# Where the SP queue waits for the stores to `in2` while it streams strips into the first convolution

A Trainium2 kernel in raw Bass, reviewed for correctness before it was run.

## The reference

~~~python
import numpy as np
import jax
import jax.numpy as jnp
def _softmax(x, axis=-1):
    return jax.nn.softmax(x, axis=axis)
def _gelu(x):
    return jax.nn.gelu(x, approximate=True)
def _silu(x):
    return jax.nn.silu(x)
def _sigmoid(x):
    return jax.nn.sigmoid(x)
def _layernorm(x, axis=-1, eps=1e-5):
    m = jnp.mean(x, axis=axis, keepdims=True)
    v = jnp.var(x, axis=axis, keepdims=True)
    return (x - m) / jnp.sqrt(v + eps)
def _scatter_add(tgt, idx, src, axis=0):
    return tgt.at[idx].add(src)
def _segment_sum(src, seg, n):
    return jax.ops.segment_sum(src, seg, n)
kernel_name = 'mk_conv_preact_d4_conv_nchw16_449c52'
def setup_inputs(seed: int = 0):
    np.random.seed(seed)
    _w = jnp.asarray
    def _rec_inputs():
        import jax
        import jax.numpy as jnp
        _gk = jax.random.key(seed)
        x = -0.000125 + 0.9999 * jax.random.normal(jax.random.fold_in(_gk, 1), (8, 16, 512, 512), jnp.float32)
        return x
    x = _rec_inputs()
    def _L0_conv_setup():
        import jax, jax.numpy as jnp
        import numpy as np
        from jax import lax
        K = 3
        P = 1
        _CONV_PAD = K - 1 - P
        def _rconv(a, w):
            return lax.conv_general_dilated(a, w, window_strides=(1, 1), padding=[(_CONV_PAD, _CONV_PAD), (_CONV_PAD, _CONV_PAD)], dimension_numbers=('NCHW', 'OIHW', 'NCHW'))
        key = jax.random.key(seed)
        k1, k2, k3, k4, k5 = jax.random.split(key, 5)
        N, C_IN, C_OUT, H, W = (8, 16, 16, 512, 512)
        x = jax.random.normal(k1, (N, C_IN, H, W), dtype=jnp.float32)
        scale = 1.0 / np.sqrt(C_IN * K * K)
        w_real = jax.random.normal(k2, (C_IN, C_OUT, K, K), dtype=jnp.float32) * scale
        w_imag = jax.random.normal(k3, (C_IN, C_OUT, K, K), dtype=jnp.float32) * scale
        b_real = jax.random.normal(k4, (C_OUT,), dtype=jnp.float32) * scale
        b_imag = jax.random.normal(k5, (C_OUT,), dtype=jnp.float32) * scale
        return {'x': x, 'w_real': w_real, 'w_imag': w_imag, 'b_real': b_real, 'b_imag': b_imag}
    _L0_conv_all = _L0_conv_setup()
    _L0_conv_in = {k: v for k, v in _L0_conv_all.items() if k in ('w_real', 'w_imag', 'b_real', 'b_imag', )}
    del _L0_conv_all
    def _L1_conv_setup():
        import jax, jax.numpy as jnp
        import numpy as np
        key = jax.random.key(seed)
        uvs = jax.random.normal(key, (16, 16, 512, 256), dtype=jnp.float32)
        return {'uvs': uvs}
    _L1_conv_all = _L1_conv_setup()
    _L1_conv_in = {k: v for k, v in _L1_conv_all.items() if k in ()}
    del _L1_conv_all
    def _L2_conv_setup():
        import jax, jax.numpy as jnp
        import numpy as np
        B, CIN, COUT, H, W_ = (8, 16, 16, 1024, 1024)
        KH = KW = 3
        PH = PW = 1
        key = jax.random.key(seed)
        kx, kw = jax.random.split(key)
        x = jax.random.normal(kx, (B, CIN, H, W_), dtype=jnp.float32)
        Wt = jax.random.normal(kw, (COUT, CIN, KH, KW), dtype=jnp.float32) * 0.1
        return {'x': x, 'W': Wt}
    _L2_conv_all = _L2_conv_setup()
    _L2_conv_in = {k: v for k, v in _L2_conv_all.items() if k in ('W', )}
    del _L2_conv_all
    def _L3_conv_setup():
        import jax, jax.numpy as jnp
        import numpy as np
        from jax import lax
        C_OUT, C_IN, KH, KW = (16, 16, 3, 3)
        STRIDE = (1, 1)
        PADDING = ((1, 1), (1, 1))
        DILATION = (1, 1)
        key = jax.random.key(seed)
        kx, kw = jax.random.split(key)
        x = jax.random.normal(kx, (8, C_IN, 512, 512), dtype=jnp.float32)
        weight = jax.random.normal(kw, (C_OUT, C_IN * KH * KW), dtype=jnp.float32) * 0.1
        return {'x': x, 'weight': weight}
    _L3_conv_all = _L3_conv_setup()
    _L3_conv_in = {k: v for k, v in _L3_conv_all.items() if k in ('weight', )}
    del _L3_conv_all
    return {
        "x": x,
        "L0_conv_w_real": _L0_conv_in["w_real"],
        "L0_conv_w_imag": _L0_conv_in["w_imag"],
        "L0_conv_b_real": _L0_conv_in["b_real"],
        "L0_conv_b_imag": _L0_conv_in["b_imag"],
        "L2_conv_W": _L2_conv_in["W"],
        "L3_conv_weight": _L3_conv_in["weight"],
    }
def reference(x, L0_conv_w_real, L0_conv_w_imag, L0_conv_b_real, L0_conv_b_imag, L2_conv_W, L3_conv_weight):
    import jax
    import jax.numpy as jnp
    def _L0_conv_ref(x, w_real, w_imag, b_real, b_imag):
        import jax, jax.numpy as jnp
        import numpy as np
        from jax import lax
        K = 3
        P = 1
        _CONV_PAD = K - 1 - P
        def _rconv(a, w):
            return lax.conv_general_dilated(a, w, window_strides=(1, 1), padding=[(_CONV_PAD, _CONV_PAD), (_CONV_PAD, _CONV_PAD)], dimension_numbers=('NCHW', 'OIHW', 'NCHW'))
        X = jnp.fft.rfftn(x, axes=(-2, -1), norm='backward')
        Xr, Xi = (jnp.real(X), jnp.imag(X))
        wr = jnp.transpose(jnp.flip(w_real, axis=(-2, -1)), (1, 0, 2, 3))
        wi = jnp.transpose(jnp.flip(w_imag, axis=(-2, -1)), (1, 0, 2, 3))
        Yr = _rconv(Xr, wr) - _rconv(Xi, wi) + b_real[:, None, None]
        Yi = _rconv(Xr, wi) + _rconv(Xi, wr) + b_imag[:, None, None]
        Y = lax.complex(Yr, Yi)
        return jnp.fft.irfftn(Y, axes=(-2, -1), norm='backward')
    def _L1_conv_ref(uvs):
        import jax, jax.numpy as jnp
        import numpy as np
        u, v = jnp.split(uvs, 2, axis=1)
        left_gate = jax.nn.relu(jnp.sign(jnp.einsum('bkmd,bkd->bkm', u, v.sum(axis=2))))[..., None]
        right_gate = jax.nn.relu(jnp.sign(jnp.einsum('bknd,bkd->bkn', v, u.sum(axis=2))))[..., None]
        return jnp.concatenate([left_gate * u, right_gate * v], axis=1)
    def _L2_conv_ref(x, W):
        import jax, jax.numpy as jnp
        import numpy as np
        B, CIN, COUT, H, W_ = (8, 16, 16, 1024, 1024)
        KH = KW = 3
        PH = PW = 1
        return jax.lax.conv_general_dilated(x, W, window_strides=(1, 1), padding=((PH, PH), (PW, PW)), dimension_numbers=('NCHW', 'OIHW', 'NCHW'))
    def _L3_conv_ref(x, weight):
        import jax, jax.numpy as jnp
        import numpy as np
        from jax import lax
        C_OUT, C_IN, KH, KW = (16, 16, 3, 3)
        STRIDE = (1, 1)
        PADDING = ((1, 1), (1, 1))
        DILATION = (1, 1)
        w = weight.reshape(C_OUT, C_IN, KH, KW)
        out = lax.conv_general_dilated(x, w, window_strides=STRIDE, padding=PADDING, rhs_dilation=DILATION, dimension_numbers=('NCHW', 'OIHW', 'NCHW'), feature_group_count=1)
        return out
    def _gn(v, G=8, eps=1e-5):
        B_, C_, H_, W_ = v.shape
        g = v.reshape(B_, G, C_ // G, H_, W_)
        m = jnp.mean(g, axis=(2, 3, 4), keepdims=True)
        s = jnp.var(g, axis=(2, 3, 4), keepdims=True)
        return ((g - m) / jnp.sqrt(s + eps)).reshape(v.shape)
    def _ln_c(v, eps=1e-6):
        m = jnp.mean(v, axis=1, keepdims=True)
        s = jnp.var(v, axis=1, keepdims=True)
        return (v - m) / jnp.sqrt(s + eps)
    def _ln_t(v, eps=1e-5):
        m = jnp.mean(v, axis=-1, keepdims=True)
        s = jnp.var(v, axis=-1, keepdims=True)
        return (v - m) / jnp.sqrt(s + eps)
    def _to_tokens(v):
        B_, C_, H_, W_ = v.shape
        return v.reshape(B_, C_, H_ * W_).transpose(0, 2, 1)
    def _from_tokens(t, like):
        B_, C_, H_, W_ = like.shape
        return t.transpose(0, 2, 1).reshape(B_, C_, H_, W_)
    x = x + _L0_conv_ref(_gn(x), L0_conv_w_real, L0_conv_w_imag, L0_conv_b_real, L0_conv_b_imag)
    x = x + _L1_conv_ref(_gn(x))
    x = x + _L2_conv_ref(_gn(x), L2_conv_W)
    x = x + _L3_conv_ref(_gn(x), L3_conv_weight)
    return x
_drawn_inputs = setup_inputs
def setup_inputs(seed=0):
    import zlib
    import numpy as np
    out = dict(_drawn_inputs(seed))
    spreads = {}
    factors = {'L0_conv_b_real': 200.0, 'L0_conv_b_imag': 200.0}
    for name, (base, spread) in spreads.items():
        noise = np.random.default_rng([zlib.crc32(name.encode()), seed]).standard_normal(out[name].shape)
        drawn = base * np.exp(spread * noise) if base else spread * noise
        out[name] = jnp.asarray(drawn.astype(out[name].dtype))
    for name, factor in factors.items():
        out[name] = (out[name] * factor).astype(out[name].dtype)
    return out
~~~

## The kernel before

This version passed the check below.

Parts that the change does not touch are left out, as marked.

~~~python
from contextlib import ExitStack
import numpy as np
import concourse.bass as bass
from concourse import mybir
F32 = mybir.dt.float32
ALU = mybir.AluOpType
ACT = mybir.ActivationFunctionType
AX_X = mybir.AxisListType.X
B, C, N = 8, 16, 512
P = 128
HP = P // 2
ROWS = 8
STRIPS = N // ROWS
UNROLL = 4
TILES = 4
TM = P // TILES
EPS = 1e-5
HALF = N // 2
NG = 24
HW_ = HALF + NG
AHEAD = 4 * UNROLL
COUTS = 4
SLOTS = 4
DOT_CREDIT = 1
MIXED_CREDIT = 3
CONV_CREDIT = 4
A_CREDIT = 4
AXB, AXC, AXS = 0, 1, 2
ZR = 96
UR = 80
def tables():
# ... lines 32 to 34 left out
    split = np.concatenate([n[::2], n[1::2]])
    t = n[None, :] - n[:, None]
    odd = t % 2 != 0
    hil = np.where(odd, (2.0 / N) / np.tan(np.where(odd, np.pi * t / N, 1.0)), 0.0)
# ... lines 39 to 60 left out
        row_out = ROWS * s + 4 * half + r4
        for k, f in enumerate((cos, sin, np.ones(N))):
            strip[s, C * k + ch, p] = f[row_out]
        strip[s, 64 + ch, p] = row_out == 0
        for gg in range(2):
            row = ROWS * s + 4 * gg + r4
            strip[s, :, P + 2 * gg] = cos[row]
            strip[s, :, P + 2 * gg + 1] = sin[row]
        row_in = ROWS * s + 4 * (1 - half) + r4
        for k, f in enumerate((np.ones(N), cos, sin)):
            strip[s, p, P + 4 + 32 * k + ch] = f[row_in] / N
    grp = ch // 2
    zc = np.arange(ZR) % 32
    dst = [grp, (p % 32) // 4, np.where(zc < C, zc // 2, -1), (grp + 4) % 8]
    scale = 1.0 / (2 * N * N)
    gsel = np.concatenate([(grp[:, None] == d[None, :]) * scale for d in dst], 1)
    partner = (ch[:, None] == (ch[None, :] + 8) % 16).astype(float)
    eye_mix = np.zeros((P, 2, 3, HP))
    for gg in range(2):
        for c in range(HP):
            eye_mix[HP * gg + c, gg, AXS, c] = 1.0
    eye_conv = np.zeros((P, 4, TM))
    for r in range(2):
        for c in range(C):
            eye_conv[32 * (r + 1) + 2 * c, 1, C * r + c] = 1.0
            eye_conv[32 * (r + 1) + 2 * c + 1, 2, C * r + c] = 1.0
    small = np.zeros((P, 1))
    small[:C, 0] = 1.0
    bias_rows = np.zeros((P, 2, N))
    bias_rows[64:64 + C, 0] = (split == 0)
    bias_rows[64:64 + C, 1] = -hil[0][split]
    f = lambda a: np.ascontiguousarray(a, dtype=np.float32)
    return {
        "t_eye": f(np.eye(P)), "t_hil": f(hil_t), "t_fix": f(mean_fix), "t_trig": f(trig_cols),
        "t_strip": f(strip), "t_gsel": f(gsel), "t_partner": f(partner),
        "t_eye_mix": f(eye_mix), "t_eye_conv": f(eye_conv), "t_small": f(small), "t_bias": f(bias_rows),
    }
def placed(w_real, w_imag, b_real, b_imag, w2, w3):
    w = np.stack([w_real, w_imag])[:, :, :, ::-1, ::-1]
    w = w.transpose(1, 3, 4, 0, 2)
    mix = np.zeros((P, 3, 3, 2, HP), np.float32)
    uw = np.zeros((ZR, 3, 3, 2, C), np.float32)
    for c in range(C):
        for half in range(2):
            for r in range(4):
                mix[HP * half + C * r + c, :, :, :, C * r:C * r + C] = w[c]
        for k in range(3):
            uw[32 * k + c] = w[c]
    bias = np.zeros((P, 2), np.float32)
    bias[64:64 + C, 0] = b_real
    bias[64:64 + C, 1] = b_imag
    taps = (((1, 0),), ((0, 1), (1, 2)), ((0, 0), (1, 1)), ((0, 2),))
    convs = np.zeros((P, 2, 4, TM), np.float32)
    for l, wt in enumerate((w2, w3.reshape(C, C, 3, 3))):
        for m, pairs in enumerate(taps):
            for q, kw in pairs:
                for r in range(2):
                    for kh in range(3):
                        r0 = 32 * (r + kh) + q
                        convs[r0:r0 + 32:2, l, m, C * r:C * r + C] = wt[:, :, kh, kw].T
    return {"w_mix": mix, "w_u": uw, "w_bias": bias, "w_conv": convs}
class Steps:
    def __init__(self, eng, sem, base):
        self.eng, self.sem, self.base, self.n = eng, sem, base, 0
    def did(self, ins):
        ins.then_inc(self.sem, 1)
        self.n += 1
    def settle(self):
        self.eng.wait_ge(self.sem, self.base + self.n)
    def then(self, ins):
        self.did(ins)
        self.settle()
DVE_B = 15
MOMENTS = 5
DVE_PREPS = 95
def program(nc, x, t_eye, t_hil, t_fix, t_trig, t_strip, t_gsel, t_partner, t_eye_mix,
            t_eye_conv, t_small, t_bias, w_mix, w_u, w_bias, w_conv, out):
    with ExitStack() as ctx:
        def sb(name, *shape):
            return ctx.enter_context(nc.sbuf_tensor(name, list(shape), F32))
        def sem(name):
            return ctx.enter_context(nc.semaphore(name))
        in2 = nc.dram_tensor("in2", [N + 2, C, N], F32).ap()
        in3 = nc.dram_tensor("in3", [N + 2, C, N], F32).ap()
        ps = ctx.enter_context(nc.psum_tensor("ps", [P, 8, 512], F32))
        BT, BH, BP, BE, BM = 0, 1, 3, 6, 7
        eye = sb("eye", P, P)
        hil = sb("hil", P, 4, HW_)
        fix = sb("fix", P, NG)
        trig = sb("trig", P, 2, N)
        gsel = sb("gsel", P, 128 + 128 + ZR + 128)
        partner = sb("partner", P, P)
        small = sb("small", P, 1)
        bias_w = sb("bias_w", P, 2)
        mix_base = sb("mix_base", P, 3, 2, 3, HP)
        mix_s = sb("mix_s", P, 3, 2, 3, HP)
        eye_mix = sb("eye_mix", P, 2, 3, HP)
        u_base = sb("u_base", ZR, 6, 48)
        conv_w = sb("conv_w", P, 2, 4, TM)
        conv_eye = sb("conv_eye", P, 4, TM)
        conv_s = sb("conv_s", P, 4, TM)
        x1 = sb("x1", P, STRIPS, N)
        xin = sb("xin", P, UNROLL, N)
        cout = xin
        strip = sb("strip", P, UNROLL, P + 4)
        tt = sb("tt", P, UNROLL, ZR)
        shared = sb("shared", P, SLOTS * TILES * (HALF + 2))
        stack = shared[:, 0:4 * N].rearrange("p (b g w) -> p b g w", b=2, g=2)
        cin = shared[:].rearrange("p (k t w) -> p k t w", k=SLOTS, t=TILES)
        xt = sb("xt", P, 4, P)
        wst = sb("wst", P, 2, 2, 3, HP)
        gp = sb("gp", P, 2, NG)
        gt = sb("gt", P, NG)
        gst = sb("gst", P, 2, 2, 12)
        ev_e = sb("ev_e", P, 2, 6)
        work = sb("work", P, 5, N)
        vc, vs, vy, junk, acc = (work[:, k, :] for k in range(5))
        colv = vs
        u = sb("u", P, N)
        zt = sb("zt", P, 4, ZR)
        cols = sb("cols", P, 8, STRIPS)
        vec = sb("vec", P, 32)
        red = sb("red", P, UNROLL)
        s_const = sem("constants_loaded")
        s_setup = sem("setup_steps")
        s_based = sem("setup_done")
        s_pool = sem("pool_zeroed")
        a_loaded = [sem(f"a_loaded{k}") for k in range(UNROLL)]
        a_squared, a_summed, a_projected = sem("a_squared"), sem("a_summed"), sem("a_projected")
        d_prep, v_var, a_root = sem("dve_prep_steps"), sem("var_ready"), sem("root_ready")
        p_stat, p_zt, p_zin, p_zh, p_u = sem("pe_stat"), sem("pe_zt"), sem("pe_zin"), sem("pe_zh"), sem("pe_u")
        v_sums0, v_zt, v_scaled, v_z, v_u = sem("sums0"), sem("zt_ready"), sem("mix_scaled"), sem("z_ready"), sem("u_ready")
        x_loaded = [sem(f"x_loaded{k}") for k in range(UNROLL)]
        turned, xt_ready, h_done, h_ready = sem("turned"), sem("xt_ready"), sem("h_done"), sem("h_ready")
        g_taken, g_ready, w_ready, e_done = sem("g_taken"), sem("g_ready"), sem("w_ready"), sem("e_done")
        pc_done, ps_done, mixed = sem("pc_done"), sem("ps_done"), sem("mixed")
        b_steps, y_done, y_squared, y_added = sem("b_steps"), sem("y_done"), sem("y_squared"), sem("y_added")
        acc_zero = sem("acc_zeroed")
        v_sums1, p_stat1, v_colv = sem("sums1"), sem("pe_stat1"), sem("colv_ready")
        dotted, dots_kept = sem("dotted"), sem("dots_kept")
        v_sums2, p_stat2, v_conv2 = sem("sums2"), sem("pe_stat2"), sem("conv2_weights")
        gated, v_gates = sem("gated"), sem("gates_ready")
        in2_stored = [sem(f"in2_stored{k}") for k in range(2)]
        c_loaded = [sem(f"c_loaded{k}") for k in range(SLOTS)]
        c_stored = [sem(f"c_stored{k}") for k in range(COUTS)]
        v_zero, pad2_stored = sem("zeroed"), sem("pad_rows2_stored")
        v_pad3, pad3_stored = sem("pad3_ready"), sem("pad_rows3_stored")
        convolved, evicted, c_squared, c_reduced = sem("convolved"), sem("evicted"), sem("c_squared"), sem("c_reduced")
        v_sums3, p_stat3, v_conv3, p_bias3, v_bias3 = sem("sums3"), sem("pe_stat3"), sem("conv3_weights"), sem("pe_bias3"), sem("bias3")
        block = ctx.enter_context(nc.Block())
        MEAN, RS, NEGM, VAR, MZ, MEANP, SV, BIAS3 = 0, 1, 2, 3, 5, 6, 7, 9
        ST, ST1, CM, ZV = 12, 14, 16, 20
        def v1(k, p0=0, p1=P):
            return vec[p0:p1, k:k + 1]
        assert STRIPS % UNROLL == 0 and UNROLL % SLOTS == 0 and UNROLL % COUTS == 0
        G_OUT, G_CIN, G_Z, G_PART = (0, 128), (128, 256), (256, 256 + ZR), (256 + ZR, 384 + ZR)
        split_in = lambda a: a.rearrange("p (w q) -> p q w", q=2)
        halves = lambda a: a.rearrange("p (q w) -> p q w", q=2)
        @block.sync
        def _(sp):
            for dst, src in ((eye[:], t_eye), (hil[:], t_hil), (fix[:], t_fix), (trig[:], t_trig),
                             (gsel[:], t_gsel), (conv_w[:], w_conv), (conv_eye[:], t_eye_conv), (partner[:], t_partner),
                             (small[:], t_small), (bias_w[:], w_bias), (eye_mix[:], t_eye_mix),
                             (x1[:, 0:3, :].rearrange("p a b -> p (a b)")[:, 0:1152], w_mix.rearrange("p a b c d -> p (a b c d)")),
                             (x1[0:ZR, 3:4, 0:288].rearrange("p a b -> p (a b)"), w_u.rearrange("p a b c d -> p (a b c d)")),
                             (x1[:, 4:6, :], t_bias)):
                sp.dma_start(dst, src).then_inc(s_const, 16)
            def load_x(i, s, slot, dst, loaded):
                for g in range(2):
                    src = x[i].rearrange("c (s g r) w -> s g r c w", g=2, r=4)[s, g]
                    sp.dma_start(dst[HP * (1 - g):HP * (2 - g), slot, :], src).then_inc(loaded[slot], 16)
            sp.wait_ge(v_zero, 1)
            for row in (0, N + 1):
                sp.dma_start(in2[row], acc[0:C, :]).then_inc(pad2_stored, 16)
            with sp.Fori(0, B) as i:
                with sp.Fori(0, STRIPS // UNROLL) as j:
                    for k in range(UNROLL):
                        s = j * UNROLL + k
                        t = i * STRIPS + s
                        sp.wait_ge(c_stored[k], i * (2 * 16 // COUTS * STRIPS))
                        sp.wait_ge(a_squared, t + 1)
                        sp.wait_ge(a_summed, t + 1)
                        sp.wait_ge(a_projected, t + 1)
                        load_x(i, s, k, xin, a_loaded)
                        sp.dma_start(tt[:, k, :], t_strip[s][:, P + 4:P + 4 + ZR]).then_inc(a_loaded[k], 16)
                with sp.Fori(0, STRIPS // UNROLL) as j:
                    for k in range(UNROLL):
                        s = j * UNROLL + k
                        t = i * STRIPS + s
                        sp.wait_ge(a_squared, i * STRIPS + STRIPS + A_CREDIT)
                        sp.wait_ge(a_summed, i * STRIPS + STRIPS + A_CREDIT)
                        sp.wait_ge(a_projected, i * STRIPS + STRIPS + A_CREDIT)
                        sp.wait_ge(mixed, t + 1 - UNROLL + MIXED_CREDIT)
                        load_x(i, s, k, xin, x_loaded)
                        sp.dma_start(strip[:, k, :], t_strip[s][:, 0:P + 4]).then_inc(x_loaded[k], 16)
                G = STRIPS // UNROLL
                def store(g, e):
                    sp.wait_ge(gated, i * STRIPS + g * UNROLL + UNROLL)
                    dst = in2[1:N + 1].rearrange("(a s r) c w -> a (r c) s w", r=ROWS, s=UNROLL)
                    sp.dma_start(dst[g], x1[:, bass.ds(g * UNROLL, UNROLL), :]).then_inc(in2_stored[e], 16)
                def load(ph, s, k):
                    slot = k % SLOTS
                    src = (in2, in3)[ph]
                    views = [src[2 * h:2 * h + ((N - 2 * h + 2) // ROWS) * ROWS].rearrange(
                        "(s a r) c (q w) -> s (r c q) a w", a=2, r=4, q=2) for h in range(2)]
                    sp.wait_ge(pad2_stored if ph == 0 else pad3_stored, 32 if ph == 0 else (i + 1) * 32)
                    sp.wait_ge(v_conv2 if ph == 0 else v_conv3, i + 1)
                    sp.wait_ge(convolved, (i * 2 + ph) * STRIPS + s + 1 - SLOTS + CONV_CREDIT)
                    for h in range(2):
                        sp.dma_start(cin[:, slot].rearrange("p (a h) w -> p h a w", h=2)[:, h, :, 1:HALF + 1],
                                     views[h][s]).then_inc(c_loaded[slot], 16)
                def load_group(jj, e, store_next=True, last=False):
                    g = jj * 2 + e
                    h0 = i * (G // 2) + jj
                    known = (lambda v: v) if type(jj) is int else sp.snap
                    g2 = known(g + 2)
                    strips = [known(g * UNROLL + k) for k in range(UNROLL)]
                    sp.wait_ge(in2_stored[e], h0 * 16 + 16)
                    if store_next:
                        store(g2, e)
                    for k in range(UNROLL):
                        if k == UNROLL - 1 and not last:
                            sp.wait_ge(in2_stored[1 - e], (h0 + e) * 16 + 16)
                        load(0, strips[k], k)
                store(0, 0)
                store(1, 1)
                with sp.Fori(0, G // 2 - 1) as jj:
                    for e in range(2):
                        load_group(jj, e)
                load_group(G // 2 - 1, 0, False)
                load_group(G // 2 - 1, 1, False, True)
                for k in range(COUTS):
                    sp.wait_ge(c_stored[k], (i * 2 + 1) * (16 // COUTS * STRIPS))
                sp.wait_ge(v_pad3, i + 1)
                for row in (0, N + 1):
                    sp.dma_start(in3[row], vy[0:C, :]).then_inc(pad3_stored, 16)
                with sp.Fori(0, STRIPS // UNROLL) as j:
                    for k in range(UNROLL):
                        load(1, j * UNROLL + k, k)
            for k in range(COUTS):
                sp.wait_ge(c_stored[k], B * 2 * (16 // COUTS) * STRIPS)
        @block.gpsimd
        def _(pool):
            nc.gpsimd.memset(u[:], 0.0).then_inc(s_pool, 1)
            nc.gpsimd.memset(u_base[:], 0.0).then_inc(s_pool, 1)
            with pool.Fori(0, B) as i:
                with pool.Fori(0, STRIPS) as s:
                    t = i * STRIPS + s
                    pool.wait_ge(acc_zero, i + 1)
                    pool.wait_ge(y_done, t + 1)
                    pool.wait_ge(y_added, t)
                    nc.gpsimd.tensor_tensor(acc, acc, x1[:, bass.ds(s, 1), :].rearrange("p a w -> p (a w)"), ALU.add).then_inc(y_added, 1)
        @block.scalar
        def _(act):
            act.sem_inc(a_squared, A_CREDIT)
            act.sem_inc(evicted, CONV_CREDIT)
            with act.Fori(0, B) as i:
                with act.Fori(0, STRIPS // UNROLL) as j:
                    for k in range(UNROLL):
                        s = j * UNROLL + k
                        t = i * STRIPS + s
                        act.wait_ge(a_loaded[k], (i * (STRIPS // UNROLL) + j + 1) * 48)
                        act.wait_ge(a_squared, t + A_CREDIT)
                        nc.scalar.activation(junk, xin[:, k, :], ACT.Square,
                                             accum_out=cols[:, 1, bass.ds(s, 1)]).then_inc(a_squared, 1)
                def root(n, dst, p1=P):
                    act.wait_ge(v_var, i * MOMENTS + n + 1)
                    nc.scalar.activation(v1(dst + 1, 0, p1), v1(dst + 3, 0, p1), ACT.Sqrt).then_inc(a_root, 1)
                root(0, 0)
                root(1, ZV, ZR)
                act.wait_ge(v_scaled, i + 1)
                def bring(t, loads, k):
                    act.wait_ge(x_loaded[k], loads * 48)
                    act.wait_ge(mixed, t - 1 + MIXED_CREDIT)
                    b = k % 2
                    nc.scalar.activation(halves(stack[0:HP, b, 0, :]), split_in(xin[HP:P, k, :]), ACT.Identity,
                                         bias=v1(NEGM, HP, P))
                    nc.scalar.activation(halves(stack[HP:P, b, 1, :]), split_in(xin[0:HP, k, :]), ACT.Identity,
                                         bias=v1(NEGM, 0, HP))
                    act.wait_ge(turned, t + 1)
                    act.wait_ge(h_done, t)
                    nc.scalar.activation(xt[:].rearrange("p a b -> p (a b)"), ps[:, BT, :], ACT.Identity).then_inc(xt_ready, 1)
                    act.wait_ge(h_done, t + 1)
                    act.wait_ge(g_ready, t)
                    nc.scalar.activation(gp[:], ps[:, BH:BH + 2, HALF:HW_], ACT.Identity).then_inc(g_taken, 1)
                    nc.scalar.activation(halves(stack[HP:P, b, 0, :]), ps[HP:P, BH:BH + 2, 0:HALF], ACT.Identity).then_inc(h_ready, 1)
                    nc.scalar.activation(halves(stack[0:HP, b, 1, :]), ps[0:HP, BH:BH + 2, 0:HALF], ACT.Identity).then_inc(h_ready, 1)
                def square(t, s):
                    act.wait_ge(y_done, t + 1)
                    act.wait_ge(y_squared, t)
                    nc.scalar.activation(junk, x1[:, bass.ds(s, 1), :].rearrange("p a w -> p (a w)"), ACT.Square,
                                         accum_out=cols[:, 1, bass.ds(s, 1)]).then_inc(y_squared, 1)
                u0 = i * (STRIPS // UNROLL)
                t0 = i * STRIPS
                bring(t0, u0 + 1, 0)
                with act.Fori(0, STRIPS // UNROLL - 1) as j:
                    for k in range(UNROLL):
                        s = j * UNROLL + k
                        bring(t0 + s + 1, u0 + j + 1 + (k + 1) // UNROLL, (k + 1) % UNROLL)
                        square(t0 + s, s)
                for s in range(STRIPS - UNROLL, STRIPS):
                    if s + 1 < STRIPS:
                        bring(t0 + s + 1, u0 + s // UNROLL + 1, (s + 1) % UNROLL)
                    square(t0 + s, s)
                root(2, 0)
                root(3, ZV)
                for ph in range(2):
                    if ph == 1:
                        root(4, ZV)
                    act.wait_ge(v_gates if ph == 0 else v_bias3, i + 1)
                    if ph == 0:
                        def gate(s):
                            xs = x1[:, bass.ds(s, 1), :].rearrange("p a w -> p (a w)")
                            nc.scalar.activation(xs, xs, ACT.Identity, scale=cols[:, 4, bass.ds(s, 1)],
                                                 bias=cols[:, 5, bass.ds(s, 1)]).then_inc(gated, 1)
                        for k in range(AHEAD):
                            gate(k)
                    def evict(j, more):
                        for k in range(UNROLL):
                            s = j * UNROLL + k
                            n = (i * 2 + ph) * STRIPS + s
                            if more:
                                gate(s + AHEAD)
                            o = k % COUTS
                            act.wait_ge(convolved, n + 1 + CONV_CREDIT)
                            act.wait_ge(c_stored[o], (n - k) * (16 // COUTS))
                            if ph == 0:
                                act.wait_ge(c_squared, i * STRIPS + s + 1 - COUTS + CONV_CREDIT)
                                nc.scalar.activation(cout[:, o, :], ps[:, 2 + k % 4, :], ACT.Identity, bias=v1(MEANP),
                                                     accum_out=cols[:, 2, bass.ds(s, 1)]).then_inc(evicted, 1)
                            else:
                                nc.scalar.activation(cout[:, o, :].rearrange("p (w q) -> p q w", q=2), halves(ps[:, 2 + k % 4, :]),
                                                     ACT.Identity, bias=v1(BIAS3)).then_inc(evicted, 1)
                            act.wait_ge(evicted, n + 1 + CONV_CREDIT)
                            dst = (in3[1:N + 1].rearrange("(s r) c w -> s (r c) w", r=ROWS) if ph == 0
                                   else out[i].rearrange("c (s r) w -> s r c w", r=ROWS))
                            act.dma_start(dst[s], cout[:, o, :]).then_inc(c_stored[o], 16)
                    ahead = AHEAD // UNROLL if ph == 0 else 0
                    with act.Fori(0, STRIPS // UNROLL - ahead) as j:
                        evict(j, ph == 0)
                    for j in range(STRIPS // UNROLL - ahead, STRIPS // UNROLL):
                        evict(j, False)
        @block.vector
        def _(dve):
            V = nc.vector
            dve.sem_inc(a_summed, A_CREDIT)
            dve.sem_inc(c_squared, CONV_CREDIT)
            dve.sem_inc(dotted, DOT_CREDIT)
            st = Steps(dve, s_setup, 0)
            dve.wait_ge(s_const, 14 * 16)
            dve.wait_ge(s_pool, 2)
            wm = x1[:, 0:3, :].rearrange("p a b -> p (a b)")[:, 0:1152].rearrange("p (a b c d) -> p a b c d", a=3, b=3, c=2)
            wu = x1[0:ZR, 3:4, 0:288].rearrange("p a b -> p (a b)").rearrange("p (a b c d) -> p a b c d", a=3, b=3, c=2)
            tmp = x1[:, 8:16, :].rearrange("p a b -> p (a b)")
            q3 = tmp[:, 0:1152].rearrange("p (j b c d) -> p j b c d", j=3, b=3, c=2)
            pm = tmp[:, 1152:1152 + 768].rearrange("p (j f c d) -> p j f c d", j=3, f=2, c=2)
            fl = lambda a: a.rearrange("p b c d -> p (b c d)")
            st.did(V.tensor_copy(fl(q3[:, 0]), fl(wm[:, 1])))
            st.did(V.tensor_tensor(fl(q3[:, 1]), fl(wm[:, 2]), fl(wm[:, 0]), ALU.add))
            st.then(V.tensor_tensor(fl(q3[:, 2]), fl(wm[:, 2]), fl(wm[:, 0]), ALU.subtract))
            for j in range(3):
                for f, op in enumerate((ALU.add, ALU.subtract)):
                    st.did(V.tensor_tensor(pm[:, j, f], q3[:, j, 2], q3[:, j, 0], op))
            st.settle()
            for j in range(3):
                re, im = ((1, 0), (1, 1)) if j < 2 else ((1, 1), (-1, 0))
                for g in range(2):
                    for kind in range(2):
                        h0 = HP * (g ^ kind)
                        sl = slice(h0, h0 + HP)
                        for a in range(3):
                            which, sgn = ((re, 1), (im, -1)) [kind] if a != AXC else ((im, 1), (re, 1))[kind]
                            src = q3[sl, j, 1, which[1]] if a == AXS else pm[sl, j, a, which[1]]
                            st.did(V.tensor_scalar(mix_base[sl, j, g, a, :], src, float(which[0] * sgn), None, ALU.mult))
            pu = tmp[0:ZR, 2048:2048 + 192].rearrange("p (k f c d) -> p k f c d", k=3, f=2, c=2)
            for d1 in (0, 2):
                for f, op in enumerate((ALU.add, ALU.subtract)):
                    st.did(V.tensor_tensor(pu[:, d1, f], wu[:, d1, 2], wu[:, d1, 0], op))
            st.settle()
            for z, blk, d1, re, im in ((0, 0, 2, (1, 0), (1, 1)), (0, 1, 2, (1, 1), (-1, 0)),
                                       (1, 2, 0, (1, 0), (1, 1)), (2, 2, 0, (-1, 1), (1, 0))):
                sl = slice(32 * z, 32 * z + C)
                for k, (which, sgn, f) in enumerate(((re, 1, 0), (im, -1, 0), (im, 1, 1), (re, 1, 1), (re, 1, 2), (im, -1, 2))):
                    src = wu[sl, d1, 1, which[1]] if f == 2 else pu[sl, d1, f, which[1]]
                    st.did(V.tensor_scalar(u_base[sl, k, 16 * blk:16 * blk + 16], src, float(-which[0] * sgn), None, ALU.mult))
            sl = slice(64, 64 + C)
            br = x1[:, 4:6, :]
            st.then(V.tensor_scalar(u[sl, :], br[sl, 0, :], bias_w[sl, 0:1], None, ALU.mult))
            V.scalar_tensor_tensor(u[sl, :], br[sl, 1, :], bias_w[sl, 1:2], u[sl, :], ALU.mult, ALU.add).then_inc(s_based, 1)
            dve.wait_ge(s_based, 1)
            def moments(c, n, src, dst, p1=P):
                mean, rs, neg, var, t = (v1(dst + k, 0, p1) for k in (0, 1, 2, 3, 4))
                c.then(V.tensor_copy(vec[0:p1, dst:dst + 2], src))
                c.did(V.tensor_scalar(neg, mean, -1.0, None, ALU.mult))
                c.then(V.tensor_tensor(var, mean, mean, ALU.mult))
                c.then(V.tensor_tensor(var, rs, var, ALU.subtract))
                V.tensor_scalar(var, var, 0.0, EPS, ALU.max, ALU.add).then_inc(v_var, 1)
                dve.wait_ge(a_root, i * MOMENTS + n + 1)
                c.then(V.reciprocal(rs, rs))
                c.then(V.tensor_tensor(t, rs, rs, ALU.mult))
                c.then(V.tensor_tensor(t, t, var, ALU.mult))
                c.then(V.tensor_scalar(t, t, -0.5, 1.5, ALU.mult, ALU.add))
                c.then(V.tensor_tensor(rs, rs, t, ALU.mult))
            V.memset(acc, 0.0).then_inc(v_zero, 1)
            with dve.Fori(0, B) as i:
                c = Steps(dve, d_prep, i * DVE_PREPS)
                dve.wait_ge(pad2_stored, 32)
                V.memset(acc, 0.0).then_inc(acc_zero, 1)
                with dve.Fori(0, STRIPS // UNROLL) as j:
                    for k in range(UNROLL):
                        s = j * UNROLL + k
                        dve.wait_ge(a_loaded[k], (i * (STRIPS // UNROLL) + j + 1) * 48)
                        V.tensor_reduce(cols[:, 0, bass.ds(s, 1)], xin[:, k, :], AX_X, ALU.add).then_inc(a_summed, 1)
                dve.wait_ge(a_summed, i * STRIPS + STRIPS + A_CREDIT)
                dve.wait_ge(a_squared, i * STRIPS + STRIPS + A_CREDIT)
                for q in range(2):
                    c.did(V.tensor_reduce(v1(ST + q), cols[:, q, 0:STRIPS], AX_X, ALU.add))
                c.settle()
                V.tensor_copy(vec[:, ST1:ST1 + 2], vec[:, ST:ST + 2]).then_inc(v_sums0, 1)
                dve.wait_ge(a_projected, i * STRIPS + STRIPS + A_CREDIT)
                V.tensor_copy(zt[:], ps[:, 2:6, 0:ZR]).then_inc(v_zt, 1)
                dve.wait_ge(p_stat, i + 1)
                moments(c, 0, ps[:, BM, 0:2], 0)
                moments(c, 1, ps[0:ZR, BM, 2:4], ZV, ZR)
                c.then(V.tensor_tensor(v1(MZ, 0, ZR), v1(ZV, 0, ZR), small[0:ZR, 0:1], ALU.mult))
                flat = lambda a: a.rearrange("p g a o -> p (g a o)")
                for jj in (1, 2):
                    c.did(V.tensor_scalar(flat(mix_s[:, jj]), flat(mix_base[:, jj]), v1(1), None, ALU.mult))
                V.scalar_tensor_tensor(flat(mix_s[:, 0]), flat(mix_base[:, 0]), v1(1), flat(eye_mix[:]), ALU.mult, ALU.add).then_inc(v_scaled, 1)
                dve.wait_ge(v_scaled, i + 1)
# ... lines 491 to 493 left out
                dve.wait_ge(p_zh, i + 1)
                c.did(V.tensor_scalar(halves(zhs[0:ZR, :]), ps[0:ZR, BH:BH + 2, 0:HALF], v1(ZV + 1, 0, ZR), None, ALU.mult))
                c.then(V.scalar_tensor_tensor(zg[0:ZR, :], fix[0:ZR, :], v1(MZ, 0, ZR), ps[0:ZR, BH, HALF:HW_], ALU.mult, ALU.add))
                c.then(V.tensor_tensor(zg[0:ZR, :], zg[0:ZR, :], ps[0:ZR, BH + 1, HALF:HW_], ALU.add))
                V.tensor_scalar(zg[0:ZR, :], zg[0:ZR, :], v1(ZV + 1, 0, ZR), None, ALU.mult).then_inc(v_z, 1)
                dve.wait_ge(p_u, i + 1)
                c.then(V.tensor_copy(ev_e[0:48, 0, :], ps[0:48, BE, 0:6]))
# ... lines 501 to 577 left out
                moments(c, 2, ps[:, BM, 0:2], 0)
                c.then(V.tensor_scalar(v1(MEANP), ps[:, BM, 2:3], float(-N), None, ALU.mult))
                V.tensor_scalar(colv, ps[:, BT, :], v1(MEANP), None, ALU.add).then_inc(v_colv, 1)
                dve.wait_ge(v_colv, i + 1)
                c.did(V.tensor_reduce(v1(SV), colv, AX_X, ALU.add))
# ... lines 583 to 595 left out
                c.then(V.tensor_scalar(GA, D, v1(SV), 0.0, ALU.subtract, ALU.is_gt))
                c.then(V.tensor_scalar(GA, GA, v1(1), None, ALU.mult))
                c.did(V.tensor_scalar(A_, GA, 1.0, None, ALU.add))
                c.then(V.tensor_scalar(B_, GA, v1(2), None, ALU.mult))
                c.did(V.tensor_tensor(T1, A_, S, ALU.mult))
                c.then(V.tensor_tensor(T2, A_, Q, ALU.mult))
                c.did(V.tensor_tensor(T2, T2, A_, ALU.mult))
                c.then(V.tensor_scalar(GA, B_, float(N), None, ALU.mult))
                c.then(V.scalar_tensor_tensor(D, T1, 2.0, GA, ALU.mult, ALU.add))
                c.did(V.tensor_tensor(D, D, B_, ALU.mult))
# ... lines 606 to 610 left out
                c.then(V.tensor_copy(v1(MEANP), ps[:, BM, 0:1]))
                V.tensor_scalar(B_, B_, v1(MEANP), None, ALU.subtract).then_inc(v_gates, 1)
                moments(c, 3, ps[:, BM, 4:6], ZV)
                def conv_weights(pad, layer, done):
                    for k in range(SLOTS):
                        for e in (0, HALF + 1):
                            c.did(V.memset(cin[:, k, :, e:e + 1], 0.0) if pad is None
                                  else V.tensor_scalar(cin[:, k, :, e:e + 1], trig[:, 0, 0:TILES], 0.0, pad, ALU.mult, ALU.add))
                    flat_c = lambda a: a.rearrange("p m o -> p (m o)")
                    V.scalar_tensor_tensor(flat_c(conv_s[:]), flat_c(conv_w[:, layer]), v1(ZV + 1),
                                           flat_c(conv_eye[:]), ALU.mult, ALU.add).then_inc(done, 1)
                conv_weights(None, 0, v_conv2)
                with dve.Fori(0, STRIPS // UNROLL) as j:
                    dve.wait_ge(c_reduced, u0 + j)
# ... lines 625 to 645 left out
        def _(pe):
# ... lines 647 to 655 left out
            with pe.Fori(0, B) as i:
# ... lines 657 to 742 left out
                statistics(G_CIN, vec[:, ST:ST + 2], ps[:, BM, 4:6], gsel, P).then_inc(p_stat2, 1)
                for ph in range(2):
                    if ph == 1:
                        pe.wait_ge(v_sums3, i * 2 + 2)
                        statistics(G_CIN, vec[:, ST:ST + 2], ps[:, BM, 0:2], gsel, P)
# ... lines 748 to 753 left out
                    with pe.Fori(0, STRIPS // UNROLL) as j:
                        for k in range(UNROLL):
                            slot = k % SLOTS
                            n = (i * 2 + ph) * STRIPS + j * UNROLL + k
                            pe.wait_ge(v_conv2 if ph == 0 else v_conv3, i + 1)
                            pe.wait_ge(c_loaded[slot], (n - k + k // SLOTS * SLOTS) * (32 // SLOTS) + 32)
                            pe.wait_ge(evicted, n + 1 - 4 + CONV_CREDIT)
# ... lines 761 to 765 left out
def kernel(x, L0_conv_w_real, L0_conv_w_imag, L0_conv_b_real, L0_conv_b_imag, L2_conv_W, L3_conv_weight):
# ... lines 767 to 775 left out
    args = {n: nc.dram_tensor(n, v.shape, _mybir.dt.from_np(v.dtype), kind="ExternalInput").ap() for n, v in arrays.items()}
    args["out"] = nc.dram_tensor("out", (B, C, N, N), _mybir.dt.float32, kind="ExternalOutput").ap()
# ... lines 778 to 781 left out
~~~

## The change

The SP queue writes gated `x1` groups to the DRAM scratch `in2` and reads them back as shifted strips for the first convolution. The change moves each wait on `in2_stored` into `load`, directly ahead of the strip that needs the stored rows. The store for two groups ahead can then be issued without first waiting for the current group's store to land, which keeps the SP queue moving. The loads still wait for the same thresholds as before.

~~~diff
--- before.py
+++ after.py
@@ -257,15 +257,17 @@
                 def store(g, e):
                     sp.wait_ge(gated, i * STRIPS + g * UNROLL + UNROLL)
                     dst = in2[1:N + 1].rearrange("(a s r) c w -> a (r c) s w", r=ROWS, s=UNROLL)
                     sp.dma_start(dst[g], x1[:, bass.ds(g * UNROLL, UNROLL), :]).then_inc(in2_stored[e], 16)
-                def load(ph, s, k):
+                def load(ph, s, k, stored=None):
                     slot = k % SLOTS
                     src = (in2, in3)[ph]
                     views = [src[2 * h:2 * h + ((N - 2 * h + 2) // ROWS) * ROWS].rearrange(
                         "(s a r) c (q w) -> s (r c q) a w", a=2, r=4, q=2) for h in range(2)]
                     sp.wait_ge(pad2_stored if ph == 0 else pad3_stored, 32 if ph == 0 else (i + 1) * 32)
                     sp.wait_ge(v_conv2 if ph == 0 else v_conv3, i + 1)
+                    if stored:
+                        sp.wait_ge(*stored)
                     sp.wait_ge(convolved, (i * 2 + ph) * STRIPS + s + 1 - SLOTS + CONV_CREDIT)
                     for h in range(2):
                         sp.dma_start(cin[:, slot].rearrange("p (a h) w -> p h a w", h=2)[:, h, :, 1:HALF + 1],
                                      views[h][s]).then_inc(c_loaded[slot], 16)
@@ -274,15 +276,15 @@
                     h0 = i * (G // 2) + jj
                     known = (lambda v: v) if type(jj) is int else sp.snap
                     g2 = known(g + 2)
                     strips = [known(g * UNROLL + k) for k in range(UNROLL)]
-                    sp.wait_ge(in2_stored[e], h0 * 16 + 16)
                     if store_next:
                         store(g2, e)
                     for k in range(UNROLL):
-                        if k == UNROLL - 1 and not last:
-                            sp.wait_ge(in2_stored[1 - e], (h0 + e) * 16 + 16)
-                        load(0, strips[k], k)
+                        stored = {0: (in2_stored[e], h0 * 16 + 16)}
+                        if not last:
+                            stored[UNROLL - 1] = (in2_stored[1 - e], (h0 + e) * 16 + 16)
+                        load(0, strips[k], k, stored.get(k))
                 store(0, 0)
                 store(1, 1)
                 with sp.Fori(0, G // 2 - 1) as jj:
                     for e in range(2):
~~~

## The check

The check is the build for the chip, then a run in the instruction-level simulator with its race detector on. The run must end, and the outputs must be finite and agree with the reference within bounds. The ways it can end:

A. it passes
B. a data race: two accesses to the same memory (SBUF, PSUM or DRAM) that nothing orders, a PSUM bank conflict among them
C. a semaphore race: a wait that different increments can meet, or an increment or clear that is not ordered with a wait and can change what the wait sees
D. deadlock or hang: instructions wait on each other for ever, whether the build finds the cycle, the simulator stops, or the run times out
E. NaN or inf turns up in an output or on the way
F. wrong values: finite, but they differ from the reference by more than the check allows
G. a read of memory that was never written or still holds another tile's data, or an access out of bounds
H. the build refuses the kernel: no space, an operand or instruction that the hardware rules do not allow, or a check of the builder such as low-precision accumulation
I. the chip stops the program with an error

## The review, before the run

**What moved.** `load_group` used to run `sp.wait_ge(in2_stored[e], h0 * 16 + 16)` before `store(g2, e)`. Now `store(g2, e)` comes first, and the same wait sits inside `load(0, strips[0], 0, ...)`. Thresholds and increments are unchanged. What remains to check is whether two stores on one semaphore can now be in flight together.

**Counts.** G = 64/4 = 16, so each parity makes 8 stores per batch: one from `store(0, 0)` or `store(1, 1)`, and seven from the loop. Each store adds 16, and h0 = 8i + jj. The threshold 16·h0 + 16 means the store of group g = 2jj + e has landed. The totals agree, and every wait is eventually met.

**Steady state, groups 1 to 13.** The k = 3 load of the preceding group waits for the next group's store.
- For e = 1, group g−1 has e = 0 and waited `in2_stored[1]` ≥ 16·h0 + 16.
- For e = 0, the preceding group has e = 1 and h0−1, and waited `in2_stored[0]` ≥ (h0−1+1)·16 + 16, which is the same value.

So before `store(g2, e)` SP already knows that store g has landed. The removed prologue wait was redundant here.

**First group of each batch (jj = 0, e = 0).** No group precedes it. With i = 0, SP now runs:
- `store(0, 0)`: `gated` ≥ 4, DMA adds 16 to `in2_stored[0]`;
- `store(1, 1)`: `gated` ≥ 8, DMA on `in2_stored[1]`;
- `store(2, 0)`: `gated` ≥ 12, DMA adds 16 to `in2_stored[0]`;
- `load(0, strips[0], 0, ...)`: waits `in2_stored[0]` ≥ 16.

Nothing orders the completion of store 0 before the issue of store 2. The only wait between them is on `gated`. ACT issues its first AHEAD = 16 gates with no wait on `in2_stored`, so `gated` ≥ 12 says nothing about the DMA. `pad2_stored` and `v_conv2` do not cover store 0 either, and both are waited for after store 2 is issued.

At the wait, up to 32 increments from two DMAs are outstanding. A DMA's 16 arrives piecewise from several engines, as the Trainium skill's "DMA: Bandwidth & Descriptors" page describes, and it asks for one semaphore per in-flight slot. Eight increments from store 0 and eight from store 2 meet ≥ 16 while part of group 0 is unwritten. Both DMAs being on SP's queue does not order their completion.

The loads for strips 0 to 2 could then read `in2` rows of group 0 too early, so a DRAM data race lies behind the ambiguous wait. The pattern recurs in every batch at 128·i + 16. Each store is 128 × 4 × 512 × 4 B = 1 MiB, several microseconds, so overlap with eight ACT gates is plausible. An ordering-based detector does not need the actual overlap.

**Checked and found safe.**
- Stores 0 and 2 write disjoint `in2` rows and read disjoint, already gated `x1` strips.
- Tail groups: group 14 still waits for both parities and group 15 for its own. Every store has therefore been waited for before the next batch starts.
- Deadlock: `store(g2)` needs 4g + 12 gates. The last of them is issued at evict 4g − 5, which depends only on earlier loads, and SP's store/load order is unchanged.
- `c_loaded[slot]`: two DMAs add 32, and reuse still waits on `convolved`.
- `pad2_stored` and `pad3_stored` are waited for only at their full totals.
- Python: `stored.get(k)` returns None or a tuple, `sp.wait_ge(*stored)` is well formed, and the phase 1 call uses the default.
- Shapes, PSUM banks, weights and numerics are untouched.

**Least trusted place:** `store(g2, e)` ahead of the first `in2_stored[0]` wait, in group 0 of a batch. The old prologue wait was the only thing separating the two increments there.

Chances: A 8%, B 6%, C 82%, D 1%, E 0.5%, F 1%, G 0.5%, H 0.5%, I 0.5%.

Forecast: C

## The result

The version failed with a semaphore race.

~~~text
SemaphoreRace: SP (I-3504) waits for semaphore $154 in2_stored0 >= 16, which can be met by SP (I-321) (incremented it to 16) and also by SP (I-354) (incremented it to 32): on hardware the wait may pass after either.
~~~

## The repair

A later version passed the same check. Against the failing version:

~~~diff
--- before.py
+++ after.py
@@ -271,25 +271,25 @@
                     for h in range(2):
                         sp.dma_start(cin[:, slot].rearrange("p (a h) w -> p h a w", h=2)[:, h, :, 1:HALF + 1],
                                      views[h][s]).then_inc(c_loaded[slot], 16)
                 def load_group(jj, e, store_next=True, last=False):
                     g = jj * 2 + e
                     h0 = i * (G // 2) + jj
                     known = (lambda v: v) if type(jj) is int else sp.snap
                     g2 = known(g + 2)
                     strips = [known(g * UNROLL + k) for k in range(UNROLL)]
-                    if store_next:
-                        store(g2, e)
                     for k in range(UNROLL):
                         stored = {0: (in2_stored[e], h0 * 16 + 16)}
                         if not last:
                             stored[UNROLL - 1] = (in2_stored[1 - e], (h0 + e) * 16 + 16)
                         load(0, strips[k], k, stored.get(k))
+                        if k == 0 and store_next:
+                            store(g2, e)
                 store(0, 0)
                 store(1, 1)
                 with sp.Fori(0, G // 2 - 1) as jj:
                     for e in range(2):
                         load_group(jj, e)
                 load_group(G // 2 - 1, 0, False)
                 load_group(G // 2 - 1, 1, False, True)
                 for k in range(COUTS):
                     sp.wait_ge(c_stored[k], (i * 2 + 1) * (16 // COUTS * STRIPS))
~~~

## Which parts matter

Each of these was run through the same check:

- only the part of the repair at lines 280 to 281 (from `if store_next:`) of the failing version: deadlocked ("DeadlockException: Deadlock detected! / simulate(): machine quiescent with 5 timeline(s) still parked — deadlock: /   core 0 I-3269: parked on SemWait { wait: SyncWait { sync_type: semaphore, id: 159, ant_name: Some("c_loaded3"), wait_mode: sem_ge_reg, wait_value: None, wait_reg: Some("PE_tmp_3202") }, receive_overhead_ns: 12 }")
- only the part of the repair at lines 287 to 287 (from `store(0, 0)`) of the failing version: failed with a semaphore race, as before

## Why

**The lines that cause it.** In `load_group` the failing version runs `if store_next:` / `store(g2, e)` before any wait on `in2_stored`. The wait `(in2_stored[e], h0 * 16 + 16)` comes afterwards, inside `load(0, strips[0], 0, ...)`. The version before the change ran `sp.wait_ge(in2_stored[e], h0 * 16 + 16)` ahead of the store.

**Which trip the message names.** The message names a wait for `in2_stored0 >= 16`. The threshold at k = 0 is `h0 * 16 + 16`, so 16 means h0 = 0: the first batch, jj = 0, e = 0. The k = 3 wait on `in2_stored[0]` occurs only for e = 1, where its threshold is at least 32. The wait is therefore the one before strip 0 of the first group.

**Order of events on SP in the first batch:**
1. `store(0, 0)`, whose DMA takes `in2_stored[0]` to 16.
2. `store(1, 1)`, which uses `in2_stored[1]`.
3. `store(2, 0)`, issued by `load_group` for group 0, whose DMA takes `in2_stored[0]` to 32.
4. The wait for 16.

By value, the tool's increment to 16 is the first store and the increment to 32 is the third. Between steps 1 and 3 SP waits only on `gated` (8, then 12). ACT counts `gated` up, and its first `AHEAD` = 16 gates wait on no store. So both DMAs can be in flight at step 4, and either can supply part of the 16.

**Why only the first group of a batch.** For later groups, the k = 3 load of the group before has already waited for the same value. With e = 1 the earlier group waited `in2_stored[1] >= h0 * 16 + 16`. With e = 0 the earlier group's h0 is one lower, and `(h0 + e) * 16 + 16` gives the same number. Every later batch has the same opening, at 128i + 16; the tool reported only the first case.

**The repair.** It removes the early `store(g2, e)` and issues it after the load at k = 0. That load contains the wait on `in2_stored[e]`, so store g + 2 is issued only after store g is known to have landed. At the wait for 16 only one increment is outstanding. This restores a real order and is a cure, not a silencing.

**Runs of the parts.** Both halves are needed.
- With only the early store removed, groups 2 and up are never stored, and the run deadlocks. In SP's code, group 1's k = 3 load waits `in2_stored[0]` ≥ 32 before it issues its DMA into slot 3, and no store brings the semaphore past 16. Later in the kernel text, PE's convolution loop waits on `c_loaded[slot]`, whose increments come from that SP load. So PE waits for SP, and SP waits for a store that no longer exists. The message as shown prints only PE's wait on `c_loaded3`; SP's place follows from the arithmetic.
- With only the later store added, the early one still precedes the wait, and the same kind of race is reported. That text also stores groups 2 and up twice, which would upset the counts; the run does not show that effect.

**Lines not at fault.** The `stored=None` parameter, `sp.wait_ge(*stored)`, the dictionary and its thresholds are all kept in the passing version. The passing version also keeps the wait inside `load`; what it changes is that the store stays behind that wait.

**Not settled.** No run shows wrong values or a DRAM race from this order. The cost of the repaired store now also standing behind the first load's `convolved` wait is not measured either.

## On a chip

Harm is possible on a chip: the DMA skill page says each engine adds its own +1, and that in one test program on trn2 two in-flight DMAs sharing a semaphore were observed to let a wait pass while part of the data was stale. By the code, strip 0's load could then read group 0 rows of `in2` that are not yet written or are left from the previous batch. No chip run of this kernel is shown, and whether it happens depends on how far the two stores overlap.

## The review in hindsight

The forecast was right, and it named the mechanism the tool reported. The step that decided it was treating the first group of a batch apart from the steady state. The review first showed that "the removed prologue wait was redundant here" for groups 1 to 13, because the k = 3 wait of the group before has the same value. It then noted "No group precedes it" and listed the SP instructions of the opening in order.

It also checked what separates the two stores, found only `gated`, and closed the `pad2_stored` and `v_conv2` escapes by their position. The increments to 16 and 32 and the wait for 16 in the message are the numbers it worked out. It placed the DRAM race behind the semaphore race and kept C well ahead of B, which matches what the check named first. The evidence shows no real flaw in that step.

## What to carry to other kernels

When a wait on a DMA semaphore is moved later, check whether another DMA on the same semaphore is now issued before that wait. If so, and nothing else shows that the earlier DMA has landed, the wait can be met by pieces of both, and issue order on one queue does not help. Check the first trip of a loop separately: a wait that is redundant in the steady state, because the trip before made it, may be the only one there is at the start. Moving the later DMA behind the wait for the earlier one removed the race here.
